# Moving the gated value weights and the decayed queries to GpSimd, with matching reordering on TensorE and VectorE

A Trainium2 kernel in raw Bass, reviewed for correctness before it was run.

## The reference

~~~python
import numpy as np
import jax
import jax.numpy as jnp
def _softmax(x, axis=-1):
    return jax.nn.softmax(x, axis=axis)
def _gelu(x):
    return jax.nn.gelu(x, approximate=True)
def _silu(x):
    return jax.nn.silu(x)
def _sigmoid(x):
    return jax.nn.sigmoid(x)
def _layernorm(x, axis=-1, eps=1e-05):
    m = jnp.mean(x, axis=axis, keepdims=True)
    v = jnp.var(x, axis=axis, keepdims=True)
    return (x - m) / jnp.sqrt(v + eps)
def _scatter_add(tgt, idx, src, axis=0):
    return tgt.at[idx].add(src)
def _segment_sum(src, seg, n):
    return jax.ops.segment_sum(src, seg, n)
kernel_name = 'mk_adaln_d1_jaxref_r8_c7fc19'
def setup_inputs(seed: int=0):
    np.random.seed(seed)
    _w = jnp.asarray
    def _L0_attn_setup():
        import jax, jax.numpy as jnp
        import numpy as np
        DIM = 256
        HEAD_DIM = 128
        NH = DIM // HEAD_DIM
        CHUNK = 128
        def _forward(x, Wq, bq, Wk, bk, Wv, bv, Wbeta, bbeta, Walpha, balpha):
            B, T, D = x.shape
            H, S, C = (NH, HEAD_DIM, CHUNK)
            q = (x @ Wq + bq).reshape(B, T, H, S)
            k = (x @ Wk + bk).reshape(B, T, H, S)
            v = (x @ Wv + bv).reshape(B, T, H, S)
            k = k / jnp.maximum(jnp.linalg.norm(k, axis=-1, keepdims=True), 1e-12)
            alpha_val = jax.nn.sigmoid(x @ Walpha + balpha).reshape(B, T, H, 1)
            beta = jax.nn.softplus(x @ Wbeta + bbeta).reshape(B, T, H, 1)
            pad = -T % C
            def padt(t):
                return jnp.pad(t, ((0, 0), (0, pad), (0, 0), (0, 0))) if pad else t
            qp, kp, vp = (padt(q), padt(k), padt(v))
            ap, bp = (padt(alpha_val), padt(beta))
            Tp = T + pad
            n = Tp // C
            def ch(t):
                return t.reshape(B, n, C, H, t.shape[-1]).transpose(0, 1, 3, 2, 4)
            qc, kc, vc, bc = (ch(qp), ch(kp), ch(vp), ch(bp))
            cla = jnp.cumsum(jnp.log(ch(ap) + 1e-06), axis=3)
            decay = jnp.exp(cla - jnp.swapaxes(cla, -1, -2))
            causal = jnp.tril(jnp.ones((C, C), dtype=bool))
            decay = jnp.where(causal, decay, 0.0)
            attn = jnp.einsum('bnhcd,bnhed->bnhce', qc, kc) * jnp.swapaxes(bc, -1, -2) * decay
            y_local = jnp.einsum('bnhce,bnhed->bnhcd', attn, vc)
            chunk_decay = jnp.exp(cla)
            cla_end = cla[:, :, :, -1:, :]
            total_decay = jnp.exp(cla_end)
            decay_to_end = jnp.exp(cla_end - cla)
            kw = kc * bc * decay_to_end
            delta = jnp.einsum('bnhcd,bnhce->bnhde', vc, kw)
            state0 = jnp.zeros((B, H, S, S), x.dtype)
            def step(state, inp):
                q_i, yloc_i, cd_i, td_i, d_i = inp
                y_glob = jnp.einsum('bhce,bhde->bhcd', q_i, state) * cd_i
                new_state = state * td_i + d_i
                return (new_state, y_glob + yloc_i)
            xs = (jnp.moveaxis(qc, 1, 0), jnp.moveaxis(y_local, 1, 0), jnp.moveaxis(chunk_decay, 1, 0), jnp.moveaxis(total_decay, 1, 0), jnp.moveaxis(delta, 1, 0))
            final_state, y_chunks = jax.lax.scan(step, state0, xs)
            y = jnp.moveaxis(y_chunks, 0, 1)
            y = y.transpose(0, 1, 3, 2, 4).reshape(B, Tp, D)[:, :T, :]
            surprise = jnp.linalg.norm(y_local, axis=-1).mean(axis=-1)
            surprise = surprise.reshape(B, -1, 1).mean(axis=1, keepdims=True)
            return (y, final_state, surprise, alpha_val)
        def _reference_tuple_inner(x, Wq, bq, Wk, bk, Wv, bv, Wbeta, bbeta, Walpha, balpha):
            return _forward(x, Wq, bq, Wk, bk, Wv, bv, Wbeta, bbeta, Walpha, balpha)
        key = jax.random.key(seed)
        ks = jax.random.split(key, 6)
        B, T = (2, 512)
        s = 1.0 / np.sqrt(DIM)
        def lin(k, out_dim):
            k1, k2 = jax.random.split(k)
            W = jax.random.uniform(k1, (DIM, out_dim), minval=-s, maxval=s, dtype=jnp.float32)
            b = jax.random.uniform(k2, (out_dim,), minval=-s, maxval=s, dtype=jnp.float32)
            return (W, b)
        Wq, bq = lin(ks[0], NH * HEAD_DIM)
        Wk, bk = lin(ks[1], NH * HEAD_DIM)
        Wv, bv = lin(ks[2], NH * HEAD_DIM)
        Wbeta, bbeta = lin(ks[3], NH)
        Walpha, _ = lin(ks[4], NH)
        balpha = jnp.full((NH,), 2.0, dtype=jnp.float32)
        x = jax.random.normal(ks[5], (B, T, DIM), dtype=jnp.float32)
        return {'x': x, 'Wq': Wq, 'bq': bq, 'Wk': Wk, 'bk': bk, 'Wv': Wv, 'bv': bv, 'Wbeta': Wbeta, 'bbeta': bbeta, 'Walpha': Walpha, 'balpha': balpha}
    _L0_attn_in = _L0_attn_setup()
    def _L0_ffn_setup():
        import jax, jax.numpy as jnp
        import numpy as np
        TOP_K = 4
        key = jax.random.key(seed)
        ks = jax.random.split(key, 5)
        H, I, E = (256, 96, 32)
        s = 0.02
        return {'hidden_states': jax.random.normal(ks[0], (1, 128, H), jnp.float32), 'router_w': jax.random.normal(ks[1], (E, H), jnp.float32) * s, 'gate_w': jax.random.normal(ks[2], (E, I, H), jnp.float32) * s, 'up_w': jax.random.normal(ks[3], (E, I, H), jnp.float32) * s, 'down_w': jax.random.normal(ks[4], (E, H, I), jnp.float32) * s}
    _L0_ffn_in = _L0_ffn_setup()
    _L0_c = _w((lambda *s: np.random.randn(*s).astype(np.float32) * 0.05)(8, 256))
    _L0_wmod = _w((lambda *s: np.random.randn(*s).astype(np.float32) * 0.05)(256, 6 * 256) * 256 ** (-0.5))
    _d = {'L0_attn_x': _L0_attn_in['x'], 'L0_attn_Wq': _L0_attn_in['Wq'], 'L0_attn_bq': _L0_attn_in['bq'], 'L0_attn_Wk': _L0_attn_in['Wk'], 'L0_attn_bk': _L0_attn_in['bk'], 'L0_attn_Wv': _L0_attn_in['Wv'], 'L0_attn_bv': _L0_attn_in['bv'], 'L0_attn_Wbeta': _L0_attn_in['Wbeta'], 'L0_attn_bbeta': _L0_attn_in['bbeta'], 'L0_attn_Walpha': _L0_attn_in['Walpha'], 'L0_attn_balpha': _L0_attn_in['balpha'], 'L0_ffn_router_w': _L0_ffn_in['router_w'], 'L0_ffn_gate_w': _L0_ffn_in['gate_w'], 'L0_ffn_up_w': _L0_ffn_in['up_w'], 'L0_ffn_down_w': _L0_ffn_in['down_w'], 'L0_c': _L0_c, 'L0_wmod': _L0_wmod}
    _x0 = _d['L0_attn_x']
    _d['L0_attn_x'] = jax.random.normal(jax.random.fold_in(jax.random.key(seed), 1), (8, 512, 256), dtype=_x0.dtype)
    del _x0
    return _d
def reference(L0_attn_x, L0_attn_Wq, L0_attn_bq, L0_attn_Wk, L0_attn_bk, L0_attn_Wv, L0_attn_bv, L0_attn_Wbeta, L0_attn_bbeta, L0_attn_Walpha, L0_attn_balpha, L0_ffn_router_w, L0_ffn_gate_w, L0_ffn_up_w, L0_ffn_down_w, L0_c, L0_wmod):
    def _L0_attn_ref(x, Wq, bq, Wk, bk, Wv, bv, Wbeta, bbeta, Walpha, balpha):
        import jax, jax.numpy as jnp
        import numpy as np
        DIM = 256
        HEAD_DIM = 128
        NH = DIM // HEAD_DIM
        CHUNK = 128
        def _forward(x, Wq, bq, Wk, bk, Wv, bv, Wbeta, bbeta, Walpha, balpha):
            B, T, D = x.shape
            H, S, C = (NH, HEAD_DIM, CHUNK)
            q = (x @ Wq + bq).reshape(B, T, H, S)
            k = (x @ Wk + bk).reshape(B, T, H, S)
            v = (x @ Wv + bv).reshape(B, T, H, S)
            k = k / jnp.maximum(jnp.linalg.norm(k, axis=-1, keepdims=True), 1e-12)
            alpha_val = jax.nn.sigmoid(x @ Walpha + balpha).reshape(B, T, H, 1)
            beta = jax.nn.softplus(x @ Wbeta + bbeta).reshape(B, T, H, 1)
            pad = -T % C
            def padt(t):
                return jnp.pad(t, ((0, 0), (0, pad), (0, 0), (0, 0))) if pad else t
            qp, kp, vp = (padt(q), padt(k), padt(v))
            ap, bp = (padt(alpha_val), padt(beta))
            Tp = T + pad
            n = Tp // C
            def ch(t):
                return t.reshape(B, n, C, H, t.shape[-1]).transpose(0, 1, 3, 2, 4)
            qc, kc, vc, bc = (ch(qp), ch(kp), ch(vp), ch(bp))
            cla = jnp.cumsum(jnp.log(ch(ap) + 1e-06), axis=3)
            decay = jnp.exp(cla - jnp.swapaxes(cla, -1, -2))
            causal = jnp.tril(jnp.ones((C, C), dtype=bool))
            decay = jnp.where(causal, decay, 0.0)
            attn = jnp.einsum('bnhcd,bnhed->bnhce', qc, kc) * jnp.swapaxes(bc, -1, -2) * decay
            y_local = jnp.einsum('bnhce,bnhed->bnhcd', attn, vc)
            chunk_decay = jnp.exp(cla)
            cla_end = cla[:, :, :, -1:, :]
            total_decay = jnp.exp(cla_end)
            decay_to_end = jnp.exp(cla_end - cla)
            kw = kc * bc * decay_to_end
            delta = jnp.einsum('bnhcd,bnhce->bnhde', vc, kw)
            state0 = jnp.zeros((B, H, S, S), x.dtype)
            def step(state, inp):
                q_i, yloc_i, cd_i, td_i, d_i = inp
                y_glob = jnp.einsum('bhce,bhde->bhcd', q_i, state) * cd_i
                new_state = state * td_i + d_i
                return (new_state, y_glob + yloc_i)
            xs = (jnp.moveaxis(qc, 1, 0), jnp.moveaxis(y_local, 1, 0), jnp.moveaxis(chunk_decay, 1, 0), jnp.moveaxis(total_decay, 1, 0), jnp.moveaxis(delta, 1, 0))
            final_state, y_chunks = jax.lax.scan(step, state0, xs)
            y = jnp.moveaxis(y_chunks, 0, 1)
            y = y.transpose(0, 1, 3, 2, 4).reshape(B, Tp, D)[:, :T, :]
            surprise = jnp.linalg.norm(y_local, axis=-1).mean(axis=-1)
            surprise = surprise.reshape(B, -1, 1).mean(axis=1, keepdims=True)
            return (y, final_state, surprise, alpha_val)
        def _reference_tuple_inner(x, Wq, bq, Wk, bk, Wv, bv, Wbeta, bbeta, Walpha, balpha):
            return _forward(x, Wq, bq, Wk, bk, Wv, bv, Wbeta, bbeta, Walpha, balpha)
        return _reference_tuple_inner(x, Wq, bq, Wk, bk, Wv, bv, Wbeta, bbeta, Walpha, balpha)[0]
    def _L0_ffn_ref(hidden_states, router_w, gate_w, up_w, down_w):
        import jax, jax.numpy as jnp
        import numpy as np
        TOP_K = 4
        B, S, H = hidden_states.shape
        E = router_w.shape[0]
        x = hidden_states.reshape(-1, H)
        logits = x @ router_w.T
        probs = jax.nn.softmax(logits.astype(jnp.float32), axis=-1)
        rw, sel = jax.lax.top_k(probs, TOP_K)
        rw = rw / jnp.sum(rw, axis=-1, keepdims=True)
        rw = rw.astype(x.dtype)
        def body(acc, expert):
            gw, uw, dw, e = expert
            w_tok = jnp.sum(jnp.where(sel == e, rw, 0.0), axis=-1)
            h = jax.nn.silu(x @ gw.T) * (x @ uw.T)
            y = h @ dw.T
            return (acc + w_tok[:, None] * y, None)
        acc0 = jnp.zeros_like(x)
        out, _ = jax.lax.scan(body, acc0, (gate_w, up_w, down_w, jnp.arange(E)))
        return out.reshape(B, S, H)
    x = L0_attn_x
    mod = (_silu(L0_c) @ L0_wmod).reshape(L0_c.shape[0], 6, 1, -1)
    sa, ca, ga, sb, cb, gb = (mod[:, 0], mod[:, 1], mod[:, 2], mod[:, 3], mod[:, 4], mod[:, 5])
    ga = (2 * (ga >= 0) - 1) * jnp.maximum(jnp.abs(ga), 0.25)
    gb = (2 * (gb >= 0) - 1) * jnp.maximum(jnp.abs(gb), 0.25)
    h = _layernorm(x, axis=-1) * (1 + ca) + sa
    x = x + ga * _L0_attn_ref(h, L0_attn_Wq, L0_attn_bq, L0_attn_Wk, L0_attn_bk, L0_attn_Wv, L0_attn_bv, L0_attn_Wbeta, L0_attn_bbeta, L0_attn_Walpha, L0_attn_balpha)
    h = _layernorm(x, axis=-1) * (1 + cb) + sb
    x = x + gb * _L0_ffn_ref(h, L0_ffn_router_w, L0_ffn_gate_w, L0_ffn_up_w, L0_ffn_down_w)
    return x
_drawn_inputs = setup_inputs
def setup_inputs(seed=0):
    import zlib
    import numpy as np
    out = dict(_drawn_inputs(seed))
    spreads = {'L0_attn_balpha': (2.0, 0.6)}
    factors = {'L0_attn_bq': 6.516,
     'L0_attn_bk': 7.102,
     'L0_attn_bv': 6.384,
     'L0_attn_bbeta': 8.0,
     'L0_attn_Walpha': 3.146,
     'L0_ffn_router_w': 8.0,
     'L0_ffn_gate_w': 8.0,
     'L0_ffn_up_w': 8.0,
     'L0_ffn_down_w': 8.0}
    for name, (base, spread) in spreads.items():
        noise = np.random.default_rng([zlib.crc32(name.encode()), seed]).standard_normal(out[name].shape)
        drawn = base * np.exp(spread * noise) if base else spread * noise
        out[name] = jnp.asarray(drawn.astype(out[name].dtype))
    for name, factor in factors.items():
        out[name] = (out[name] * factor).astype(out[name].dtype)
    return out
~~~

## The kernel before

This version passed the check below.

Parts that the change does not touch are left out, as marked.

~~~python
from contextlib import ExitStack
import concourse.bass as bass
from concourse import mybir
F32 = mybir.dt.float32
BF16 = mybir.dt.bfloat16
I32 = mybir.dt.int32
U32 = mybir.dt.uint32
ALU = mybir.AluOpType
ACT = mybir.ActivationFunctionType
AX = mybir.AxisListType.X
P = 128
TOP_K = 4
SLOTS = 8
TAIL = 4
NO_ROW = 1 << 20
MAGIC = float(0x5F3759DF)
LN_EPS = 1e-5
NORM_MIN_SQ = 1e-24
ALPHA_EPS = 1e-6
class Chain:
    def __init__(self, eng, sem, per):
        self.eng, self.sem, self.per = eng, sem, per
    def begin(self, round_):
        self.base, self.n = round_ * self.per, 0
    def done(self, ins):
# ... lines 26 to 36 left out
def build(nc, x, wqk, wv, wab, bqk, bv, bab, cT, wmod, rw, gu, dw, out):
    NB, T, D = x.shape
    E = rw.shape[2]
    I = dw.shape[0]
    KT = D // P
    NC = T // P
    H = D // P
    NU = NC * H
    NT = NB * NC
    N = NB * T
    ROW = D + 2
    REGION = N + P
    TRASH = E * REGION
    NBLK = N * TOP_K // P + E
    NMOD = 5
    assert KT == 2 and H == 2 and NC == 4 and NB == 8 and E == 32 and NBLK % SLOTS == 0
    routed = nc.dram_tensor("routed_rows", [TRASH + P, ROW], F32).ap()
    weighted = nc.dram_tensor("weighted_rows", [N * TOP_K, D], F32).ap()
    mod_rows = nc.dram_tensor("mod_rows", [NB, NMOD * D], F32).ap()
    ctx = ExitStack()
    with ctx:
        def sb(name, shape, dt=F32, c=ctx):
            return c.enter_context(nc.sbuf_tensor(name, shape, dt))
        def sem(name):
            return ctx.enter_context(nc.semaphore(name))
        bank = [ctx.enter_context(nc.psum_tensor(f"bank{i}", [P, 512], F32)) for i in range(8)]
# ... lines 63 to 70 left out
        NG = -(-NBLK // P)
# ... lines 72 to 76 left out
        table_dram = nc.dram_tensor("table_dram", [3 * NG, P], I32).ap()
# ... lines 78 to 141 left out
        NR = NC + NU
# ... lines 143 to 296 left out
        v_bank = [bank[i] for i in (4, 0, 1, 4)]
        def unit(u):
            return slice((u % 4) * P, (u % 4 + 1) * P)
        with nc.Block() as block:
            @block.sync
            def _(sp):
                sp.dma_start(cT_sb[:, :, :], cT).then_inc(c_loaded, 16)
                sp.dma_start(x_all[:, 0:NC, :], x[0].rearrange("(c p) f -> p c f", p=P)).then_inc(x_loaded, 16)
                sp.dma_start(wmod_sb, wmod).then_inc(wmod_loaded, 16)
                sp.dma_start(bqk_sb[:, :], bqk).then_inc(loaded, 16)
                sp.dma_start(bv8[:, :], bv.broadcast_to([NB, D])).then_inc(loaded, 16)
                sp.dma_start(wqk_sb[:, :, :], wqk).then_inc(loaded, 16)
                sp.dma_start(wv_sb[:, :, :], wv).then_inc(loaded, 16)
                for par in range(2):
                    sp.dma_start(wvb[:, par, :, D:D + 4], wab).then_inc(loaded, 16)
                sp.dma_start(bab_sb[:, :], bab.broadcast_to([P, 4])).then_inc(loaded, 16)
                sp.dma_start(rw_sb[:, :, :], rw).then_inc(loaded, 16)
                sp.wait_ge(x_loaded, 16)
                sp.dma_start(x_all[:, NC:2 * NC, :], x[1].rearrange("(c p) f -> p c f", p=P)).then_inc(x_loaded, 16)
                sp.wait_ge(gate_rows_ready, 1)
                sp.dma_start(mod_rows[:, 0:2 * D], mod8[:, 0:2, :].rearrange("p a b -> p (a b)")).then_inc(mod_stored, 16)
                sp.wait_ge(mod_stored, 16)
                sp.dma_start(mod_b[:, 0:1, 0:2 * D], mod_rows[0:1, 0:2 * D].partition_broadcast(P)).then_inc(mod_first, 16)
                sp.dma_start(mod_b[:, 1:NB, 0:2 * D], mod_rows[1:NB, 0:2 * D].partition_broadcast(P)).then_inc(mod_spread, 16)
                sp.wait_ge(rows8_ready, 1)
                sp.dma_start(mod_rows[:, 2 * D:5 * D], mod8[:, 2:5, :].rearrange("p a b -> p (a b)")).then_inc(mod_stored, 16)
                sp.wait_ge(mod_stored, 32)
                sp.dma_start(mod_b[:, :, 2 * D:4 * D], mod_rows[:, 2 * D:4 * D].partition_broadcast(P)).then_inc(mod_spread2, 16)
                sp.wait_ge(pads_ready, 2)
                sp.dma_start(routed[0:TRASH, :].rearrange("(e r) f -> r e f", r=REGION)[0:P],
                             pad_rows[:, :].unsqueeze(1).broadcast_to([P, E, ROW])).then_inc(pads_stored, 16)
                for b in range(2, NB):
                    sp.wait_ge(x_loaded, 16 * b)
# ... lines 330 to 344 left out
                sp.dma_start(repeated[:, :], table_dram[2 * NG:3 * NG, :].rearrange("(o j) p -> o (j p)", o=1)
                             .broadcast_to([P, NG * P])).then_inc(table_loaded, 16)
            @block.gpsimd
            def _(pool):
                for t, v in ((ident, 0.0), (tri_incl, 1.0), (tri_strict, 1.0), (ones_bf, 1.0)):
                    pool.memset(t[:, :], v).then_inc(pool_made, 1)
                pool.memset(pad_rows[:, :], 0.0).then_inc(pads_ready, 1)
                pool.wait_ge(pool_made, 4)
                for t, op, fill, cm, st in ((ident, ALU.not_equal, 1.0, 1, -1), (tri_incl, ALU.is_ge, 0.0, -1, 1),
                                            (tri_strict, ALU.is_gt, 0.0, -1, 1)):
                    pool.affine_select(out=t[:, :], in_=t[:, :], compare_op=op, fill=fill, base=0,
                                       pattern=[[st, P]], channel_multiplier=cm).then_inc(pool_made, 1)
                pool.iota(iota_i[:, :], pattern=[[1, E]], base=0, channel_multiplier=0).then_inc(pool_made, 1)
                pool.iota(ids[:, :, :], pattern=[[P * TOP_K, NC], [1, TOP_K]], base=0,
                          channel_multiplier=TOP_K).then_inc(pool_made, 1)
                pool.wait_ge(pads_ready, 1)
                pool.iota(pad_rows[:, D + 1:D + 2].bitcast(I32), pattern=[[0, 1]], base=NO_ROW,
                          channel_multiplier=0).then_inc(pads_ready, 1)
                pool.wait_ge(pool_made, 9)
                pool.tensor_copy(iota_e[:, :], iota_i[:, :]).then_inc(constants, 1)
                pool.wait_ge(pads_ready, 2)
                for par in range(2):
                    half = slice(par * P // 2, (par + 1) * P // 2)
                    pool.dma_start(routed[TRASH:TRASH + P, :][half], pad_rows[half, :]).then_inc(scattered[par], 16)
                pool.memset(ones_f[:, :], 1.0).then_inc(bidx_ready, 1)
                pool.iota(bidx_i[:, :], pattern=[[P, NG]], base=0, channel_multiplier=1).then_inc(bidx_ready, 1)
                pool.wait_ge(pads_stored, 16)
                def step(s, j, par, f, a, r):
                    if f:
                        wait_apart(pool, (pool_made, 9), (decay_done, s + 1))
                        pool.affine_select(out=decay[:, :, :], in_=decay[:, :, :], compare_op=ALU.is_ge, fill=0.0,
                                           base=0, pattern=[[0, NU], [1, P]], channel_multiplier=-1)\
                            .then_inc(masked, 1)
                    if r:
                        wait_apart(pool, (pool_made, 9), (slots_ready, s - 1), (rows_copied, s - 1))
                        for c in range(NC):
                            for k in range(TOP_K):
                                u = c * TOP_K + k
                                pool.indirect_dma_start(
                                    out=routed, out_offset=bass.IndirectOffsetOnAxis(ap=slot_u[:, par, u:u + 1], axis=0),
                                    in_=rows[:, par, c, k, :], in_offset=None).then_inc(scattered[par], 16)
                steps(pool, step)
                for par in range(2):
                    pool.wait_ge(scattered[par], 16 + 16 * NC * TOP_K * NB // 2)
            @block.scalar
            def _(act):
                act.preload_act_table_set("natural_log_exp_and_others")
                act.wait_ge(c_loaded, 16)
                act.activation(c_act[:, 0, :, :], cT_sb[:, :, :], ACT.Exp, scale=-1.0).then_inc(c_exp, 1)
                def rsqrt_start(value_in, ln, y, ready, ln_done, exp_done, round_):
# ... lines 395 to 397 left out
                    act.activation(y[:, :], ln[:, :], ACT.Exp, scale=-0.5).then_inc(exp_done, 1)
                def modulate(b, at):
                    act.wait_ge(xnT_done, b + 1)
                    for kt in range(KT):
# ... lines 402 to 404 left out
                def projected(s, par, g):
# ... lines 406 to 408 left out
                    act.activation(dst, bank[2 + g % 2][:, :], ACT.Identity, bias=bqk_sb[:, at:at + 1])\
                        .then_inc(qk_evac, 1)
                def copy_rows(par, tiles):
                    for c in tiles:
# ... lines 413 to 417 left out
                modulate(0, 0)
                act.wait_ge(loaded, 16 * 8)
                def step(s, j, par, f, a, r):
                    if r:
# ... lines 422 to 436 left out
                    if f:
                        act.wait_ge(lnin_ready, s + 1)
                        act.activation(lnout[:, :, :], lnin[:, :, :], ACT.Ln).then_inc(la_ready, 1)
                        if a:
                            projected(s, par, 1)
# ... lines 442 to 457 left out
                    if f:
                        projected(s, par, 2)
                        act.wait_ge(skw_ready, s + 1)
                        if a:
                            act.wait_ge(y_done, NC * s - 1)
                        for u in range(NU):
                            ins = act.activation(kw[:, u // H, (u % H) * P:(u % H + 1) * P],
# ... lines 465 to 473 left out
                    if f:
                        modulate(s + 1, (s + 1) % NB)
                        act.wait_ge(claB_done, s + 1)
                        act.wait_ge(ncla_ready, s + 1)
                        if a:
# ... lines 479 to 484 left out
                        for q in range(2):
                            ins = act.activation(cdecay[:, 4 * q:4 * q + 4, :].rearrange("p a b -> p (a b)"),
                                                 bank[2 + q][:, :], ACT.Exp)
                        ins.then_inc(cdecay_done, 1)
                steps(act, step)
                act.preload_act_table(ACT.Silu)
            @block.tensor
            def _(pe):
# ... lines 493 to 514 left out
                def scores(s, par, c):
                    wait(pe, attn_ready, NC * (s - 1) + c)
                    if c == 0:
                        pe.wait_ge(qk_evac, 4 * s)
                    for h in range(H):
                        ins = pe.matmul(bank[6][:, (c % 2) * D + h * P:(c % 2) * D + (h + 1) * P],
# ... lines 521 to 523 left out
                def y_and_delta(s, par, c):
# ... lines 525 to 528 left out
                    if c == 0:
                        pe.wait_ge(v_evac, NC * s)
                        pe.wait_ge(kw_done, s)
                    if c == 1:
                        pe.wait_ge(qs_ready, s)
                    if c > 0:
                        pe.wait_ge(state_ready, (NC - 1) * (s - 1) + c)
# ... lines 536 to 542 left out
                    if c < NC - 1:
                        for h in range(H):
                            hs = slice(h * P, (h + 1) * P)
                            ins = pe.matmul(y[:, D + h * P:D + (h + 1) * P], kw[:, c, hs],
                                            v_sb[:, 1 - par, c, hs], start=True, stop=True)
                    ins.then_inc(y_done, 1)
                def project(s, g):
                    if g == 0:
                        wait(pe, cdecay_done, s)
                    if g >= 2:
                        pe.wait_ge(qk_evac, 4 * s + g - 1)
                    at = (g + H) % 4
                    for kt in range(KT):
# ... lines 556 to 568 left out
                def step(s, j, par, f, a, r):
                    if f and not a:
                        pe.wait_ge(hT_ready, 1)
                        pe.wait_ge(loaded, 16 * 8)
                        project(s, 0)
                        project(s, 1)
                        pe.wait_ge(rows8_ready, 1)
                    if f:
                        pe.wait_ge(hT_ready, s + 1)
                        pe.wait_ge(wvb_ready, s + 1)
                        if r:
                            pe.wait_ge(base_ready, s - 1)
                        for c in range(NC):
                            if c == NC - 1:
                                pe.wait_ge(v_evac, NC * s + 1)
                            for kt in range(KT):
                                ins = pe.matmul(v_bank[c][:, 0:D + 4], hT[:, kt, c * P:(c + 1) * P], wvb[:, par, kt, :],
                                                start=kt == 0, stop=kt == KT - 1)
                            ins.then_inc(v_done, 1)
                    if a:
                        scores(s, par, 0)
# ... lines 590 to 596 left out
                    if f:
                        pe.wait_ge(la_ready, s + 1)
                        pe.wait_ge(v_evac, NC * (s + 1))
                        pe.matmul(bank[4][:, 0:NU].rearrange("p (a b) -> p a b", b=H), tri_incl[:, :],
                                  lnout[:, :, 0:H], start=True, stop=True)
                        pe.matmul(bank[4][:, NU:2 * NU].rearrange("p (a b) -> p a b", b=H),
                                  tri_incl[:, P - 1:P].broadcast_to([P, P]),
                                  lnout[:, :, 0:H], start=True, stop=True).then_inc(clas_done, 1)
                    if a:
                        y_and_delta(s, par, 1)
                        scores(s, par, 2)
                    if f:
                        pe.wait_ge(qk_evac, 4 * s + 2)
                        for u in range(NU):
                            c, h = u // H, u % H
# ... lines 612 to 622 left out
                    if f:
                        project(s, 2)
                    if r:
                        pe.wait_ge(h2T_evac, KT * (s - 1))
                        for i in range(NC):
                            for kt in range(KT):
                                ins = pe.matmul(bank[4][:, i * E:(i + 1) * E],
                                                h2T[:, kt, i * P:(i + 1) * P], rw_sb[:, kt, :],
                                                start=kt == 0, stop=kt == KT - 1)
                        ins.then_inc(logits_done, 1)
                    if a:
                        y_and_delta(s, par, 3)
                    if f:
                        project(s, 3)
                        transpose_input(s + 1)
                    if r:
                        pe.wait_ge(mask_ready, s - 1)
                        pe.wait_ge(logits_read, s - 1)
                        pos = bank[4][:, 0:(NC + 1) * E].rearrange("p (a b) -> p a b", b=E)
                        pe.matmul(pos, tri_strict[:, :], mask[:, :, :], start=True, stop=False)
                        for i in range(NC):
                            ins = pe.matmul(pos[:, i + 1:, :], ones_bf[:, :],
                                            mask[:, i:i + 1, :].broadcast_to([P, NC - i, E]),
                                            start=False, stop=i == NC - 1)
                        ins.then_inc(pos_done, 1)
                    if f:
                        pe.wait_ge(qk_evac, 4 * s + 4)
                        for u in range(NU):
                            ins = pe.matmul(bank[2 + u // 4][:, unit(u)],
                                            lnout[:, u // H, u % H:u % H + 1].broadcast_to([P, P]), tri_incl[:, :],
                                            start=True, stop=True)
                        ins.then_inc(claB_done, 1)
                steps(pe, step)
            @block.vector
            def _(dve):
                before = Chain(dve, dve_before, 2 * NC + 4)
                after = Chain(dve, dve_after, NC + 3)
                stats2_chain = Chain(dve, dve_stats2, NC)
                pre = Chain(dve, dve_pre, 10)
                zc = Chain(dve, dve_scalars, 5)
                h2c = Chain(dve, dve_h2, 1)
                topc = Chain(dve, dve_top, 2 * NC + 2)
                posc = Chain(dve, dve_pos, 8)
                def newton(ch, x, y, t):
                    ch.then(dve.scalar_tensor_tensor(out=t[:, :], in0=y[:, :], scalar=-0.5, in1=y[:, :],
                                                     op0=ALU.mult, op1=ALU.mult))
                    ch.then(dve.tensor_tensor(t[:, :], t[:, :], x[:, :], ALU.mult))
                    ch.then(dve.scalar_tensor_tensor(out=y[:, :], in0=t[:, :], scalar=1.5, in1=y[:, :],
                                                     op0=ALU.add, op1=ALU.mult))
                def input_stats(b, at, keys):
                    ch = before
                    ch.begin(b)
                    wait_apart(dve, (constants, 1), (x_loaded, 16 * at + 16))
                    for c in range(NC):
                        ch.done(dve.bn_stats(stats[:, c, :], x_all[:, bass.ds(NC * at + c, 1), :]
                                             .rearrange("p a f -> p (a f)")))
                    wait_apart(dve, (constants, 1), ch.reached())
# ... lines 680 to 682 left out
                    ch.done(dve.tensor_scalar(rs_in[:, 0:NC], mv[:, :, 1], LN_EPS, None, ALU.add))
                    if keys:
                        dve.wait_ge(ksum_ready, b)
                        dve.tensor_scalar(rs_in[:, NC:NR], ksum[:, :], NORM_MIN_SQ, None, ALU.max).then_inc(norms_in, 1)
                    else:
                        dve.memset(rs_in[:, NC:NR], 1.0).then_inc(norms_in, 1)
                def input_rsqrt(b):
                    dve.wait_ge(norms_exp, b + 1)
                    newton(before, rs_in, rs_y, rs_t)
                    before.end()
                def normalise_input(b, at):
                    for c in range(NC):
                        ins = dve.tensor_scalar(xn[:, c:c + 1, :], x_all[:, bass.ds(NC * at + c, 1), :],
                                                mv[:, c, 0:1], rs_y[:, c:c + 1], ALU.subtract, ALU.mult)
                    ins.then_inc(xn_ready, 1)
                def gate_weights(b, at, half):
                    dve.tensor_tensor(wvb[:, half, :, 0:D], wv_sb[:, :, :],
                                      mod_b[:, bass.ds(at, 1), 0:D].broadcast_to([P, KT, D]), ALU.mult)\
                        .then_inc(wvb_ready, 1)
                dve.wait_ge(c_exp, 1)
                dve.tensor_scalar(c_act[:, 0, :, :], c_act[:, 0, :, :], 1.0, None, ALU.add).then_inc(c_silu, 1)
                dve.wait_ge(c_silu, 1)
                dve.reciprocal(c_act[:, 1, :, :], c_act[:, 0, :, :]).then_inc(c_silu, 1)
                dve.wait_ge(c_silu, 2)
                dve.tensor_tensor(c_act[:, 1, :, :], c_act[:, 1, :, :], cT_sb[:, :, :], ALU.mult).then_inc(c_silu, 1)
                dve.memset(mask[:, NC, :], 0.0).then_inc(c_silu, 1)
                dve.wait_ge(constants, 1)
                pre.begin(0)
                pre.done(dve.tensor_scalar(region0[:, :], iota_e[:, :], float(REGION), None, ALU.mult))
                dve.tensor_scalar(base[:, :], iota_e[:, :], float(REGION), None, ALU.mult).then_inc(base_ready, 1)
                input_stats(0, 0, False)
                dve.wait_ge(cols_mm, 1)
                cols = bank[3][:, 0:4 * NB].rearrange("p (i k b) -> p i k b", i=2, b=NB)
                dve.tensor_copy(shiftT[:, :, :], cols[:, 0, :, :]).then_inc(cols_ready, 1)
                dve.tensor_scalar(scaleT[:, :, :], cols[:, 1, :, :], 1.0, None, ALU.add).then_inc(cols_ready, 1)
                input_rsqrt(0)
                normalise_input(0, 0)
                def gate(i, g, at):
                    pre.then(dve.tensor_scalar(gate8[:, i, 0, :], g, -1.0, None, ALU.mult))
                    pre.done(dve.scalar_tensor_tensor(out=gate8[:, i, 0, :], in0=g, scalar=0.25, in1=gate8[:, i, 0, :],
                                                      op0=ALU.max, op1=ALU.max))
                    pre.then(dve.tensor_scalar(gate8[:, i, 1, :], g, 0.0, 2.0, ALU.is_ge, ALU.mult))
                    pre.then(dve.scalar_tensor_tensor(out=mod8[:, at, :], in0=gate8[:, i, 1, :], scalar=-1.0,
                                                      in1=gate8[:, i, 0, :], op0=ALU.add, op1=ALU.mult))
                dve.wait_ge(rows_mm, 1)
                gate(0, bank[4][0:NB, 0:D], 0)
                dve.wait_ge(loaded, 16 * 8)
                dve.tensor_tensor(mod8[:, 1, :], mod8[:, 0, :], bv8[:, :], ALU.mult).then_inc(gate_rows_ready, 1)
                dve.wait_ge(rows_mm, 3)
                gate(1, bank[6][0:NB, 0:D], 4)
                pre.then(dve.tensor_scalar(mod8[:, 2, :], bank[5][0:NB, D:2 * D], 1.0, None, ALU.add))
                dve.tensor_copy(mod8[:, 3, :], bank[5][0:NB, 0:D]).then_inc(rows8_ready, 1)
                dve.wait_ge(mod_first, 16)
                gate_weights(0, 0, 0)
                def attend(s, c):
                    t = NC * (s - 1) + c
                    dve.wait_ge(scores_done, t + 1)
                    if c == 0:
                        dve.wait_ge(masked, s)
                        dve.wait_ge(skw_ready, s)
                    wait(dve, y_done, t - 1)
                    for h in range(H):
                        u = c * H + h
                        ins = dve.scalar_tensor_tensor(
                            out=attnT[:, c % 2, h, :], in0=bank[6][:, (c % 2) * D + h * P:(c % 2) * D + (h + 1) * P],
                            scalar=s_attn[:, u:u + 1], in1=decay[:, u, :], op0=ALU.mult, op1=ALU.mult)
                    ins.then_inc(attn_ready, 1)
                def update(s, c):
                    t = NC * (s - 1) + c
                    y = bank[5 if c % 2 else 7]
                    dve.wait_ge(y_done, t + 1)
                    if c < NC - 1:
                        wait(dve, state_ready, (NC - 1) * (s - 1) + c)
                        for h in range(H):
                            u = c * H + h
                            delta = y[:, D + h * P:D + (h + 1) * P]
                            if c == 0:
                                ins = dve.tensor_copy(state[:, h, :], delta)
                            else:
                                ins = dve.scalar_tensor_tensor(
                                    out=state[:, h, :], in0=state[:, h, :], scalar=cdecay[:, u, P - 1:P],
                                    in1=delta, op0=ALU.mult, op1=ALU.add)
                        ins.then_inc(state_ready, 1)
                    xt = x_all[:, bass.ds(t, 1), :]
                    dve.tensor_tensor(xt, y[:, 0:D].rearrange("p (a f) -> p a f", a=1), xt, ALU.add)\
                        .then_inc(x1_done, 1)
                def step(s, j, par, f, a, r):
                    if r:
                        ch = after
                        ch.begin(s - 2)
                        wait_apart(dve, (constants, 1), (dve_stats2, NC * (s - 1)))
                        for c in range(NC):
                            ch.done(dve.bn_aggr(mv2[:, c, :], stats2[:, c, :]))
                        ch.wait()
                        dve.tensor_scalar(rs2_in[:, :], mv2[:, :, 1], LN_EPS, None, ALU.add).then_inc(after_in, 1)
                    if f:
                        zc.begin(s)
                        for c in range(NC):
                            dve.wait_ge(v_done, NC * s + c + 1)
                            dve.tensor_tensor(v_sb[:, par, c:c + 1, :], v_bank[c][:, 0:D].rearrange("p (a f) -> p a f", a=1),
                                              mod_b[:, bass.ds(s, 1), D:2 * D], ALU.add)
                            dve.tensor_tensor(zt[:, c, :], v_bank[c][:, D:D + 4], bab_sb[:, :], ALU.add)\
                                .then_inc(v_evac, 1)
                        dve.wait_ge(v_evac, NC * (s + 1))
                        zc.done(dve.tensor_copy(zz[:, :, 0:H], zt[:, :, 0:H]))
                        dve.scalar_tensor_tensor(out=zz[:, :, H:4], in0=zt[:, :, H:4], scalar=-1.0, in1=zt[:, :, H:4],
                                                 op0=ALU.mult, op1=ALU.max).then_inc(z_ready, 1)
                    if r:
                        dve.wait_ge(after_exp, s - 1)
                        newton(after, rs2_in, rs2_y, rs2_t)
                        after.end()
                        dve.scalar_tensor_tensor(out=neg_mean[:, :], in0=mv2[:, :, 0], scalar=-1.0, in1=rs2_y[:, :],
                                                 op0=ALU.mult, op1=ALU.mult).then_inc(after_scaled, 1)
                    if a:
                        attend(s, 0)
                    if f:
                        dve.wait_ge(ez_ready, s + 1)
                        zc.then(dve.tensor_scalar(lnin[:, :, :], ez[:, :, :], 1.0, None, ALU.add))
                        zc.then(dve.reciprocal(lnin[:, :, 0:H], lnin[:, :, 0:H]))
                        dve.tensor_scalar(lnin[:, :, 0:H], lnin[:, :, 0:H], ALPHA_EPS, None, ALU.add)\
                            .then_inc(lnin_ready, 1)
                    if a:
                        update(s, 0)
                        attend(s, 1)
                        dve.wait_ge(cdecay_done, s)
                        dve.tensor_tensor(
                            qsT[:, :, P:T].rearrange("p h (c t) -> p h c t", t=P),
                            qT[:, 1 - par, :, P:T].rearrange("p h (c t) -> p h c t", t=P),
                            cdecay[:, H:NU, :].rearrange("p (c h) t -> p h c t", h=H), ALU.mult).then_inc(qs_ready, 1)
                    if f:
                        dve.wait_ge(la_ready, s + 1)
                        zc.done(dve.scalar_tensor_tensor(out=beta[:, :, :], in0=zt[:, :, H:4], scalar=0.0,
                                                         in1=lnout[:, :, H:4], op0=ALU.max, op1=ALU.add))
                        dve.wait_ge(clas_done, s + 1)
                        dve.tensor_scalar(ncla[:, :], bank[4][:, 0:NU], -1.0, None, ALU.mult).then_inc(ncla_ready, 1)
                        dve.wait_ge(ncla_ready, s + 1)
                        dve.tensor_tensor(end_diff[:, :], bank[4][:, NU:2 * NU], ncla[:, :], ALU.add)\
                            .then_inc(diff_ready, 1)
                    if r:
                        h2c.begin(s - 2)
                        dve.wait_ge(xn2_ready, s - 1)
                        dve.wait_ge(mod_spread2, 16)
                        h2c.then(dve.tensor_tensor(xn2[:, :, :], xn2[:, :, :],
                                                   mod_b[:, bass.ds(s - 2, 1), 2 * D:3 * D].broadcast_to([P, NC, D]),
                                                   ALU.mult))
                        dve.wait_ge(scattered[par], 16 + 16 * NC * TOP_K * (j - 1))
                        dve.tensor_tensor(rows[:, par, :, 0, 0:D], xn2[:, :, :],
                                          mod_b[:, bass.ds(s - 2, 1), 3 * D:4 * D].broadcast_to([P, NC, D]),
                                          ALU.add).then_inc(h2_ready, 1)
                        h2c.end()
# ... lines 833 to 835 left out
                    if f:
                        input_stats(s + 1, (s + 1) % NB, True)
                    if a:
                        update(s, 2)
                        attend(s, 3)
                    if f:
                        input_rsqrt(s + 1)
                        zc.done(dve.tensor_tensor(s_attn[:, :], beta[:, :, :].rearrange("p a b -> p (a b)"),
                                                  rs_y[:, NC:NR], ALU.mult))
                        zc.wait()
                        dve.wait_ge(to_end_ready, s + 1)
                        dve.tensor_tensor(s_kw[:, :], s_attn[:, :], to_end[:, :], ALU.mult).then_inc(skw_ready, 1)
                        zc.end()
                    if a:
                        stats_after(s, range(NC - 1))
                    if r:
                        dve.wait_ge(logits_done, s - 1)
                        dve.tensor_copy(logits[:, :, :].rearrange("p a b -> p (a b)"), bank[4][:, 0:NC * E])\
                            .then_inc(logits_read, 1)
                    if f:
                        normalise_input(s + 1, (s + 1) % NB)
                    if r:
                        top_experts(s, par)
                    if a:
                        update(s, 3)
                    if f:
                        if not a:
                            dve.wait_ge(mod_spread, 16)
                        gate_weights(s + 1, (s + 1) % NB, 1 - par)
                    if r:
                        places(s, par)
                    if a:
                        stats_after(s, (NC - 1,))
                def stats_after(s, tiles):
                    ch = stats2_chain
                    if 0 in tiles:
                        ch.begin(s - 1)
                    wait_apart(dve, (constants, 1), (x1_done, NC * (s - 1) + tiles[-1] + 1))
                    for c in tiles:
                        ch.done(dve.bn_stats(stats2[:, c, :], x_all[:, bass.ds(NC * (s - 1) + c, 1), :]
                                             .rearrange("p a f -> p (a f)")))
                    if NC - 1 in tiles:
                        ch.end()
                def block_table():
                    ch = Chain(dve, dve_table, 19)
                    ch.begin(0)
                    dve.wait_ge(base_ready, NB + 1)
                    ch.then(dve.tensor_tensor(counts[:, :], base[:, :], region0[:, :], ALU.subtract))
                    ch.then(dve.tensor_scalar(counts_i[:, :], counts[:, :], float(P - 1), None, ALU.add))
# ... lines 885 to 891 left out
                    ch.then(dve.tensor_tensor_scan(ends[:, :], ones_f[:, :], blocks[:, :], 0.0, ALU.mult, ALU.add))
                    ends_b = ends[:, :].unsqueeze(1).broadcast_to([P, NG, E])
                    ch.then(dve.tensor_tensor(passed[:, :, :], ends_b, bidx[:, :].unsqueeze(2).broadcast_to([P, NG, E]), ALU.is_le))
                    ch.then(dve.tensor_tensor(starts[:, :, :], passed[:, :, :], ends_b, ALU.mult))
# ... lines 896 to 916 left out
                def top_experts(s, par):
# ... lines 918 to 923 left out
                    dve.tensor_tensor(etop[:, :, :], top8[:, :, 0:TOP_K],
                                      top8[:, :, 0:1].broadcast_to([P, NC, TOP_K]), ALU.subtract).then_inc(etop_ready, 1)
                    for c in range(NC):
                        ch.done(dve.max_index(idx8[:, c, :], top8[:, c, :], logits[:, c, :]))
# ... lines 928 to 1000 left out
        with nc.Block() as block:
            @block.sync
            def _(sp):
                def load(i, j, q, found):
                    if not has(i, 0):
                        return
                    wait(sp, ye_ready, i - SLOTS + 1)
                    sp.dma_start(xe[:, q, :], routed[bass.ds(found(q, 0), P), :]).then_inc(xe_loaded[q], 16)
                block_steps(sp, load, which=0)
                sp.dma_start(gb_sb[:, :, :], mod_rows[:, 4 * D:5 * D].partition_broadcast(P)).then_inc(gb_loaded, 16)
# ... lines 1011 to 1090 left out
        with nc.Block() as block:
# ... lines 1092 to 1149 left out
            def _(act):
                flat = out.rearrange("b t f -> (b t) f")
                with act.Fori(0, NB) as j:
                    for c in range(NC):
                        act.wait_ge(out_ready, NC * j + c + 1)
                        act.dma_start(flat[bass.ds((NC * j + c) * P, P), :], res[:, c, :]).then_inc(out_stored[c], 16)
                for c in range(NC):
                    act.wait_ge(out_stored[c], 16 * NB)
        phase_b.close()
    return nc
def kernel(L0_attn_x, L0_attn_Wq, L0_attn_bq, L0_attn_Wk, L0_attn_bk, L0_attn_Wv, L0_attn_bv, L0_attn_Wbeta,
# ... lines 1161 to 1168 left out
    D = L0_attn_x.shape[2]
    E, I, _ = L0_ffn_gate_w.shape
# ... lines 1171 to 1187 left out
    aps = {n: nc.dram_tensor(f"in_{n}", a.shape, mybir.dt.from_np(a.dtype), kind="ExternalInput").ap()
           for n, a in arrays.items()}
    out = nc.dram_tensor("out", L0_attn_x.shape, F32, kind="ExternalOutput").ap()
# ... lines 1191 to 1194 left out
~~~

## The change

The change takes load off VectorE. The per-batch product of `wv_sb` with the gate rows and the product of queries with `cdecay` become `pool.tensor_tensor` instructions. TensorE computes the broadcast cumulative log decay before the routing positions, so that `cdecay` is ready sooner. VectorE drains the first two value tiles at the top of a step, before the second layernorm's aggregation.

~~~diff
--- before.py
+++ after.py
@@ -368,14 +368,26 @@
                     pool.dma_start(routed[TRASH:TRASH + P, :][half], pad_rows[half, :]).then_inc(scattered[par], 16)
                 pool.memset(ones_f[:, :], 1.0).then_inc(bidx_ready, 1)
                 pool.iota(bidx_i[:, :], pattern=[[P, NG]], base=0, channel_multiplier=1).then_inc(bidx_ready, 1)
                 pool.wait_ge(pads_stored, 16)
+                pool.wait_ge(loaded, 16 * 8)
                 def step(s, j, par, f, a, r):
                     if f:
+                        wait_apart(pool, (mod_spread, 16), (v_done, NC * s))
+                        pool.tensor_tensor(wvb[:, 1 - par, :, 0:D], wv_sb[:, :, :],
+                                           mod_b[:, bass.ds((s + 1) % NB, 1), 0:D].broadcast_to([P, KT, D]), ALU.mult)\
+                            .then_inc(wvb_ready, 1)
                         wait_apart(pool, (pool_made, 9), (decay_done, s + 1))
                         pool.affine_select(out=decay[:, :, :], in_=decay[:, :, :], compare_op=ALU.is_ge, fill=0.0,
                                            base=0, pattern=[[0, NU], [1, P]], channel_multiplier=-1)\
                             .then_inc(masked, 1)
+                        pool.wait_ge(cdecay_done, s + 1)
+                        if a:
+                            pool.wait_ge(y_done, NC * s)
+                        pool.tensor_tensor(
+                            qsT[:, :, P:T].rearrange("p h (c t) -> p h c t", t=P),
+                            qT[:, par, :, P:T].rearrange("p h (c t) -> p h c t", t=P),
+                            cdecay[:, H:NU, :].rearrange("p (c h) t -> p h c t", h=H), ALU.mult).then_inc(qs_ready, 1)
                     if r:
                         wait_apart(pool, (pool_made, 9), (slots_ready, s - 1), (rows_copied, s - 1))
                         for c in range(NC):
                             for k in range(TOP_K):
@@ -634,8 +646,15 @@
                         y_and_delta(s, par, 3)
                     if f:
                         project(s, 3)
                         transpose_input(s + 1)
+                    if f:
+                        pe.wait_ge(qk_evac, 4 * s + 4)
+                        for u in range(NU):
+                            ins = pe.matmul(bank[2 + u // 4][:, unit(u)],
+                                            lnout[:, u // H, u % H:u % H + 1].broadcast_to([P, P]), tri_incl[:, :],
+                                            start=True, stop=True)
+                        ins.then_inc(claB_done, 1)
                     if r:
                         pe.wait_ge(mask_ready, s - 1)
                         pe.wait_ge(logits_read, s - 1)
                         pos = bank[4][:, 0:(NC + 1) * E].rearrange("p (a b) -> p a b", b=E)
@@ -644,15 +663,8 @@
                             ins = pe.matmul(pos[:, i + 1:, :], ones_bf[:, :],
                                             mask[:, i:i + 1, :].broadcast_to([P, NC - i, E]),
                                             start=False, stop=i == NC - 1)
                         ins.then_inc(pos_done, 1)
-                    if f:
-                        pe.wait_ge(qk_evac, 4 * s + 4)
-                        for u in range(NU):
-                            ins = pe.matmul(bank[2 + u // 4][:, unit(u)],
-                                            lnout[:, u // H, u % H:u % H + 1].broadcast_to([P, P]), tri_incl[:, :],
-                                            start=True, stop=True)
-                        ins.then_inc(claB_done, 1)
                 steps(pe, step)
             @block.vector
             def _(dve):
                 before = Chain(dve, dve_before, 2 * NC + 4)
@@ -694,12 +706,8 @@
                     for c in range(NC):
                         ins = dve.tensor_scalar(xn[:, c:c + 1, :], x_all[:, bass.ds(NC * at + c, 1), :],
                                                 mv[:, c, 0:1], rs_y[:, c:c + 1], ALU.subtract, ALU.mult)
                     ins.then_inc(xn_ready, 1)
-                def gate_weights(b, at, half):
-                    dve.tensor_tensor(wvb[:, half, :, 0:D], wv_sb[:, :, :],
-                                      mod_b[:, bass.ds(at, 1), 0:D].broadcast_to([P, KT, D]), ALU.mult)\
-                        .then_inc(wvb_ready, 1)
                 dve.wait_ge(c_exp, 1)
                 dve.tensor_scalar(c_act[:, 0, :, :], c_act[:, 0, :, :], 1.0, None, ALU.add).then_inc(c_silu, 1)
                 dve.wait_ge(c_silu, 1)
                 dve.reciprocal(c_act[:, 1, :, :], c_act[:, 0, :, :]).then_inc(c_silu, 1)
@@ -732,9 +740,10 @@
                 gate(1, bank[6][0:NB, 0:D], 4)
                 pre.then(dve.tensor_scalar(mod8[:, 2, :], bank[5][0:NB, D:2 * D], 1.0, None, ALU.add))
                 dve.tensor_copy(mod8[:, 3, :], bank[5][0:NB, 0:D]).then_inc(rows8_ready, 1)
                 dve.wait_ge(mod_first, 16)
-                gate_weights(0, 0, 0)
+                dve.tensor_tensor(wvb[:, 0, :, 0:D], wv_sb[:, :, :], mod_b[:, 0:1, 0:D].broadcast_to([P, KT, D]), ALU.mult)\
+                    .then_inc(wvb_ready, 1)
                 def attend(s, c):
                     t = NC * (s - 1) + c
                     dve.wait_ge(scores_done, t + 1)
                     if c == 0:
@@ -766,8 +775,12 @@
                     xt = x_all[:, bass.ds(t, 1), :]
                     dve.tensor_tensor(xt, y[:, 0:D].rearrange("p (a f) -> p a f", a=1), xt, ALU.add)\
                         .then_inc(x1_done, 1)
                 def step(s, j, par, f, a, r):
+                    if f:
+                        zc.begin(s)
+                        for c in range(NC // 2):
+                            take_v(s, par, c)
                     if r:
                         ch = after
                         ch.begin(s - 2)
                         wait_apart(dve, (constants, 1), (dve_stats2, NC * (s - 1)))
@@ -775,15 +788,10 @@
                             ch.done(dve.bn_aggr(mv2[:, c, :], stats2[:, c, :]))
                         ch.wait()
                         dve.tensor_scalar(rs2_in[:, :], mv2[:, :, 1], LN_EPS, None, ALU.add).then_inc(after_in, 1)
                     if f:
-                        zc.begin(s)
-                        for c in range(NC):
-                            dve.wait_ge(v_done, NC * s + c + 1)
-                            dve.tensor_tensor(v_sb[:, par, c:c + 1, :], v_bank[c][:, 0:D].rearrange("p (a f) -> p a f", a=1),
-                                              mod_b[:, bass.ds(s, 1), D:2 * D], ALU.add)
-                            dve.tensor_tensor(zt[:, c, :], v_bank[c][:, D:D + 4], bab_sb[:, :], ALU.add)\
-                                .then_inc(v_evac, 1)
+                        for c in range(NC // 2, NC):
+                            take_v(s, par, c)
                         dve.wait_ge(v_evac, NC * (s + 1))
                         zc.done(dve.tensor_copy(zz[:, :, 0:H], zt[:, :, 0:H]))
                         dve.scalar_tensor_tensor(out=zz[:, :, H:4], in0=zt[:, :, H:4], scalar=-1.0, in1=zt[:, :, H:4],
                                                  op0=ALU.mult, op1=ALU.max).then_inc(z_ready, 1)
@@ -803,13 +811,8 @@
                             .then_inc(lnin_ready, 1)
                     if a:
                         update(s, 0)
                         attend(s, 1)
-                        dve.wait_ge(cdecay_done, s)
-                        dve.tensor_tensor(
-                            qsT[:, :, P:T].rearrange("p h (c t) -> p h c t", t=P),
-                            qT[:, 1 - par, :, P:T].rearrange("p h (c t) -> p h c t", t=P),
-                            cdecay[:, H:NU, :].rearrange("p (c h) t -> p h c t", h=H), ALU.mult).then_inc(qs_ready, 1)
                     if f:
                         dve.wait_ge(la_ready, s + 1)
                         zc.done(dve.scalar_tensor_tensor(out=beta[:, :, :], in0=zt[:, :, H:4], scalar=0.0,
                                                          in1=lnout[:, :, H:4], op0=ALU.max, op1=ALU.add))
@@ -857,16 +860,18 @@
                     if r:
                         top_experts(s, par)
                     if a:
                         update(s, 3)
-                    if f:
-                        if not a:
-                            dve.wait_ge(mod_spread, 16)
-                        gate_weights(s + 1, (s + 1) % NB, 1 - par)
                     if r:
                         places(s, par)
                     if a:
                         stats_after(s, (NC - 1,))
+                def take_v(s, par, c):
+                    dve.wait_ge(v_done, NC * s + c + 1)
+                    dve.tensor_tensor(v_sb[:, par, c:c + 1, :], v_bank[c][:, 0:D].rearrange("p (a f) -> p a f", a=1),
+                                      mod_b[:, bass.ds(s, 1), D:2 * D], ALU.add)
+                    dve.tensor_tensor(zt[:, c, :], v_bank[c][:, D:D + 4], bab_sb[:, :], ALU.add)\
+                        .then_inc(v_evac, 1)
                 def stats_after(s, tiles):
                     ch = stats2_chain
                     if 0 in tiles:
                         ch.begin(s - 1)
~~~

## The check

The check is the build for the chip, then a run in the instruction-level simulator with its race detector on. The run must end, and the outputs must be finite and agree with the reference within bounds. The ways it can end:

A. it passes
B. a data race: two accesses to the same memory (SBUF, PSUM or DRAM) that nothing orders, a PSUM bank conflict among them
C. a semaphore race: a wait that different increments can meet, or an increment or clear that is not ordered with a wait and can change what the wait sees
D. deadlock or hang: instructions wait on each other for ever, whether the build finds the cycle, the simulator stops, or the run times out
E. NaN or inf turns up in an output or on the way
F. wrong values: finite, but they differ from the reference by more than the check allows
G. a read of memory that was never written or still holds another tile's data, or an access out of bounds
H. the build refuses the kernel: no space, an operand or instruction that the hardware rules do not allow, or a check of the builder such as low-precision accumulation
I. the chip stops the program with an error

## The review, before the run

**Least trusted place: `wvb_ready`.** All its increments used to come from VectorE in program order. Now VectorE makes the first one, for batch 0, after `dve.wait_ge(mod_first, 16)`. GpSimd makes the rest, starting in step 0 with half 1.

TensorE in step 0 waits `pe.wait_ge(wvb_ready, s + 1)`, which is 1, and then reads `wvb[:, par, kt, :]` with par 0. For this wait to mean anything, the VectorE increment must come before GpSimd's first.

GpSimd's waits on other engines before its first increment are these:
- `pads_stored` 16 and `loaded` 128.
- `mod_spread` 16.
- `v_done` at `NC * s`, which is 0 when s = 0 and so orders nothing.

`mod_spread` and `mod_first` belong to two DMAs that SP issues back to back, with no wait between them. `pads_stored` lies behind `rows8_ready`, but VectorE raises that before it waits for `mod_first` and writes `wvb[:, 0]`. No path leads from VectorE's `wvb_ready` increment, or from TensorE's wait, to GpSimd's first increment.

Either increment can therefore meet the wait for 1. If GpSimd's came first, TensorE would multiply by a half 0 that is not yet written. In time the large `pads_stored` transfer probably makes VectorE win, so the values may come out right. The order is still luck, and a detector that follows ordering should report it. From s = 1 on, `v_done` of at least 4 puts GpSimd behind TensorE's first wait, so only the first trip is exposed.

**`wvb` reuse.** In step s GpSimd overwrites half 1 − par, last read by the value matmuls of step s − 1. `v_done` of `NC * s` covers them. The `D:D + 4` columns are not touched.

**`mod_b`.** VectorE no longer waits for `mod_spread`, yet `take_v` reads rows 1 and up. The path is `mod_spread`, GpSimd, `wvb_ready` of at least 2, TensorE, `v_done`, VectorE. At s = 7 GpSimd reads row 0, covered through `mod_first`, VectorE, TensorE and `v_done`.

**`qsT`.** It has one buffer. GpSimd waits `y_done` of `NC * s`, so all four tiles of batch s − 1 have been consumed. TensorE's `qs_ready` of s is met by step s − 1, and the eight increments cover the last wait for 8.

**`qT`.** GpSimd now reads half par in step s. `cdecay_done` of s + 1 follows `claB_done`, which follows `qk_evac` 4s + 4. The half is next written in step s + 2, behind TensorE's `qs_ready` wait of step s + 1.

**`cdecay`.** VectorE lost its direct wait on `cdecay_done`. `update(s, 1)` waits for `y_done`, whose matmuls waited for `qs_ready`, which followed `cdecay_done`. For overwriting, `y_and_delta(s, 3)` waits for the last `state_ready` before the moved claB matmuls, so ScalarE writes only after both readers have finished.

**claB before pos.** claB writes banks 2 and 3 and still waits for `qk_evac` 4s + 4. pos uses bank 4. No visible ScalarE step before that evacuation needs pos, so no cycle is seen.

**`take_v` split.** `v_evac` still rises in tile order. Tile 3 shares bank 4 with tile 0 and is held by `v_evac` of `NC * s + 1`. Tiles 0 and 1 do not depend on the second layernorm's chain. The function is defined before the steps are emitted.

**GpSimd legality.** The operands moved are used as SBUF tensors and the shapes match those VectorE used. The Trainium skill's GPSIMD Engine Reference bars that engine from PSUM, which neither product touches. The arithmetic is the same.

**Progress.** GpSimd scatters only after `cdecay_done`. Neither `cdecay` nor `y_done` of that step needs that scatter, so the later issue costs time only.

Chances: A 0.18, B 0.09, C 0.64, D 0.04, E 0.01, F 0.01, G 0.01, H 0.02, I 0.00.

Forecast: C

## The result

The version failed with a semaphore race.

~~~text
SemaphoreRace: Pool (I-125) increments semaphore 188:wvb_ready from 1 to 2 and is not ordered after PE (I-889)'s wait for it >= 1, which can be met by DVE (I-1539) (incremented it to 1) and also by this update: on hardware the wait may pass after either.
~~~

## The repair

A later version passed the same check. Against the failing version:

~~~diff
--- before.py
+++ after.py
@@ -366,19 +366,19 @@
                 for par in range(2):
                     half = slice(par * P // 2, (par + 1) * P // 2)
                     pool.dma_start(routed[TRASH:TRASH + P, :][half], pad_rows[half, :]).then_inc(scattered[par], 16)
                 pool.memset(ones_f[:, :], 1.0).then_inc(bidx_ready, 1)
                 pool.iota(bidx_i[:, :], pattern=[[P, NG]], base=0, channel_multiplier=1).then_inc(bidx_ready, 1)
                 pool.wait_ge(pads_stored, 16)
                 pool.wait_ge(loaded, 16 * 8)
                 def step(s, j, par, f, a, r):
                     if f:
-                        wait_apart(pool, (mod_spread, 16), (v_done, NC * s))
+                        wait_apart(pool, (mod_spread, 16), (v_done, NC * s + 1))
                         pool.tensor_tensor(wvb[:, 1 - par, :, 0:D], wv_sb[:, :, :],
                                            mod_b[:, bass.ds((s + 1) % NB, 1), 0:D].broadcast_to([P, KT, D]), ALU.mult)\
                             .then_inc(wvb_ready, 1)
                         wait_apart(pool, (pool_made, 9), (decay_done, s + 1))
                         pool.affine_select(out=decay[:, :, :], in_=decay[:, :, :], compare_op=ALU.is_ge, fill=0.0,
                                            base=0, pattern=[[0, NU], [1, P]], channel_multiplier=-1)\
                             .then_inc(masked, 1)
                         pool.wait_ge(cdecay_done, s + 1)
                         if a:
~~~

## Why

**The cause.** `wvb_ready` has two producers after the change. VectorE makes the first increment, on the product into `wvb[:, 0, :, 0:D]`, after `dve.wait_ge(mod_first, 16)`. GpSimd makes the others. Its first one, in trip s = 0, fills half 1 for the next batch.

TensorE waits for a count only: `pe.wait_ge(wvb_ready, s + 1)`, which is 1 at s = 0. That wait is meant for VectorE's increment, because the matmuls that follow read `wvb[:, par, kt, :]` with par 0.

**What stands before GpSimd's first increment.** It waits for `pads_stored` 16, `loaded` 128, `mod_spread` 16 and `v_done` at `NC * s`. At s = 0 the last is a wait for 0 and holds nothing back.

None of the others implies that VectorE has made its increment. SP issues the `mod_first` and `mod_spread` DMAs one after the other without a wait between them. `pads_stored` follows `rows8_ready`, but VectorE raises `rows8_ready` before it waits for `mod_first`. Nor does any of them imply that TensorE has passed its wait.

**The message.** A wait for >= 1 is the trip s = 0 form of `s + 1`. In the run VectorE took the count from 0 to 1 and GpSimd took it from 1 to 2, so the intended producer came first. The checker objects because GpSimd's update "is not ordered after" the wait, and the wait "can be met by" either.

**What the move lost.** In the version before, `gate_weights(s + 1, …)` stood late in VectorE's step, after `dve.wait_ge(v_done, NC * s + c + 1)` for all four tiles. The second increment therefore came after TensorE's first wait, and one engine made all of them. The new GpSimd code waits for `v_done` of `NC * s`. That is enough to protect the old contents of the half being overwritten, but it does not order the semaphore.

**The repair.** One line changes: `wait_apart(pool, (mod_spread, 16), (v_done, NC * s + 1))`. TensorE raises `v_done` to `NC * s + 1` on the first value tile's last matmul of step s. That matmul comes after `pe.wait_ge(wvb_ready, s + 1)` in TensorE's program.

At s = 0 GpSimd now cannot increment until TensorE has passed its wait, and only VectorE's increment can let it pass. In every later trip, too, the increment that makes the count s + 2 follows the wait for s + 1.

This is a cure and not a silenced check, because the order is now forced. It adds no cycle: the first value tile of step s needs GpSimd's work of step s − 1, or VectorE's at s = 0, and none from GpSimd's step s.

**What had no part in it.** The repair leaves the `qsT` product on GpSimd, the earlier claB matmuls, `take_v` and the lost direct waits on `cdecay_done` and `mod_spread` as they were. That version passed, so none of them fails this check.

**Not settled.** The failing run reports only the first trip. Whether the checker would also have objected to later trips under the old wait, where consecutive increments come from GpSimd in program order, is not shown. Giving each producer its own semaphore should also remove the ambiguity (not run).

## On a chip

It could do harm: if GpSimd's increment arrived first, TensorE could read `wvb` half 0 before VectorE had written it, and batch 0's values would then be wrong with no error raised. The code orders the two by nothing, and the issue order of `mod_first` ahead of `mod_spread` and the pad store gives no guarantee that VectorE has written half 0. In the simulated run VectorE came first, and no run on a chip is shown, so how often the bad order would occur is unknown.

## The review in hindsight

The review was right, and named the semaphore, both producers, the wait and the trip. The deciding step was to put s = 0 into the new wait: "`v_done` at `NC * s`, which is 0 when s = 0 and so orders nothing." It then followed `mod_spread` and `pads_stored` back to their sources and found that `rows8_ready` is raised before VectorE waits for `mod_first`. Its guess that VectorE would win in time agrees with the tool's "from 1 to 2".

One argument is thinner than its conclusion. "From s = 1 on, `v_done` of at least 4 puts GpSimd behind TensorE's first wait" speaks only of the wait for 1. In trip s the wait is for `s + 1`, and `v_done` of `NC * s` does not place GpSimd's new increment behind that one. What protects those trips is that VectorE's one increment is in by then, which that `v_done` does give, and that the increments which could still be confused come from GpSimd in program order, which the review did not say.

## What to carry to other kernels

When one of several equal increments of a counting semaphore moves to another engine, check each wait again: an increment beyond the count it wants that is ordered neither after the wait nor after all the increments that were meant to meet it may meet it in their place. Put the first trip's number into each guard, since a threshold of `NC * s` is a wait for 0 at s = 0. A wait that protects the reuse of a buffer need not also order the semaphore, and work that moves to another engine loses the order it had from its place in the old engine's program.
